# A change to a kernel

A Trainium2 kernel in Tile for eight cores. Each change is traced through the code before it is run; then its result is given, and at the end why.

## The inputs

From the reference program:

~~~python
kernel_name = 'mk_flamingo_gated_d1_seqx_r4_d4dccf'
~~~

The reference program's inputs, by name, type and shape, before any split over the cores:

~~~text
x: bfloat16 [4, 512, 512]
ctx_2048: bfloat16 [4, 1601, 512]
g_xattn: bfloat16 [1]
g_ffn: bfloat16 [1]
L0_ffn_w_gate: bfloat16 [512, 2048]
L0_ffn_w_up: bfloat16 [512, 2048]
L0_ffn_w_down: bfloat16 [2048, 512]
~~~

## The kernel

This version passes the check below.

~~~python
from contextlib import ExitStack
import numpy as np
import ml_dtypes
from concourse import bass, mybir
BF = mybir.dt.bfloat16
F32 = mybir.dt.float32
U16 = mybir.dt.uint16
ALU = mybir.AluOpType
ACT = mybir.ActivationFunctionType
ENG = mybir.EngineType
PSUM = bass.MemoryType.PSUM
SCALE = 1.0 / float(np.sqrt(32.0))
NKC = 13
def input_shard_spec():
    return {
        "x": (("core_a", "core_b"), None, None),
        "ctx_2048": (("core_a", "core_b"), None, None),
    }
def mask_table():
    p = np.arange(128)[:, None]
    pos = np.arange(128)
    loc = (3 - pos // 32) * 32 + pos % 32
    tabs = []
    for par in range(2):
        vis = lambda t: (p <= 2 * t[None, :] + par + 1).astype(np.float32)
        m = [np.tile(vis((loc + 32)[96:]), (1, 4)), np.tile(vis((loc - 32)[:96]), (1, 4)), np.tile(vis((loc - 96)[:32]), (1, 4))]
        tabs.append(np.concatenate(m, 1))
    return np.stack(tabs).astype(ml_dtypes.bfloat16)
def kernel(tc, ins, outs):
    nc = tc.nc
    x, ctx = ins["x"], ins["ctx_2048"]
    wg, wu, wd = ins["L0_ffn_w_gate"], ins["L0_ffn_w_up"], ins["L0_ffn_w_down"]
    out = outs[0]
    pid = nc.partition_id()
    par = nc.snap(pid % 2)
    table = nc.inline_tensor(mask_table(), name="masks")
    eye = nc.inline_tensor(np.eye(128, dtype=np.float32).astype(ml_dtypes.bfloat16), name="eye")
    with ExitStack() as es:
        one = es.enter_context(tc.tile_pool(name="one", bufs=1))
        ppool = es.enter_context(tc.tile_pool(name="pp", bufs=2))
        work = es.enter_context(tc.tile_pool(name="work", bufs=2))
        ps2 = es.enter_context(tc.tile_pool(name="ps2", bufs=2, space=PSUM))
        ps1 = es.enter_context(tc.tile_pool(name="ps1", bufs=1, space=PSUM))
        es.enter_context(tc.manual_schedule(engines={ENG.PE, ENG.Activation, ENG.DVE, ENG.SP}))
        xin = one.tile([128, 2, 2, 512], BF, name="xin")
        xv = x.rearrange("o (b a r two) d -> a r (o b) two d", b=2, a=4, two=2)
        C = one.tile([128, NKC, 512], BF, name="C")
        cv = ctx.rearrange("o s d -> (o s) d")
        ident = one.tile([128, 128], BF, name="ident")
        def load_x(eng, b, a):
            eng.dma_start(out=xin[32 * a:32 * a + 32, b], in_=xv[3 - a][:, b])
        def load_c(eng, a, b):
            eng.dma_start(out=C[:, a:b, :], in_=cv[a * 128:b * 128, :].rearrange("(k p) d -> p k d", p=128))
        load_x(nc.sync, 0, 0)
        load_x(nc.scalar, 0, 1)
        load_x(nc.sync, 0, 2)
        load_x(nc.scalar, 0, 3)
        load_c(nc.sync, 0, 2)
        nc.scalar.dma_start(out=ident[:], in_=eye[:])
        load_c(nc.sync, 2, 4)
        load_c(nc.scalar, 4, 6)
        cst = one.tile([128, 640], BF, name="cst")
        mh = one.tile([128, 1], F32, name="mh")
        nc.gpsimd.memset(mh[:], -0.5)
        zero = one.tile([128, 512], BF, name="zero")
        nc.vector.memset(zero[:], 0.0)
        warm2 = one.tile([128, 2], F32, name="warm2")
        nc.scalar.activation(warm2[:], zero[:, 0:2], ACT.Tanh)
        load_c(nc.sync, 6, 8)
        load_c(nc.sync, 8, 10)
        load_c(nc.sync, 10, 12)
        nc.gpsimd.memset(C[64:128, 12, :], 0.0)
        nc.sync.dma_start(out=C[:65, 12, :], in_=cv[1536:1601, :])
        for a in range(4):
            load_x(nc.sync, 1, a)
        nc.gpsimd.dma_start(out=cst[:], in_=table[:][bass.ds(par, 1)].rearrange("o p f -> (o p) f"))
        gx = one.tile([128, 2], BF, name="gx")
        nc.sync.dma_start(out=gx[:, 0:1], in_=ins["g_xattn"][:].partition_broadcast(128))
        nc.sync.dma_start(out=gx[:, 1:2], in_=ins["g_ffn"][:].partition_broadcast(128))
        Wg = one.tile([128, 4, 2048], BF, name="Wg")
        Wu = one.tile([128, 4, 2048], BF, name="Wu")
        Wd = one.tile([128, 4, 4, 512], BF, name="Wd")
        wgv = wg.rearrange("(k p) i -> p k i", p=128)
        wuv = wu.rearrange("(k p) i -> p k i", p=128)
        wdv = wd.rearrange("(s p c) d -> p s c d", p=128, c=4)
        for s in range(2):
            nc.sync.dma_start(out=Wg[:, 2 * s:2 * s + 2, :], in_=wgv[:, 2 * s:2 * s + 2, :])
            nc.sync.dma_start(out=Wu[:, 2 * s:2 * s + 2, :], in_=wuv[:, 2 * s:2 * s + 2, :])
        for s in range(2):
            nc.sync.dma_start(out=Wd[:, 2 * s:2 * s + 2], in_=wdv[:, 2 * s:2 * s + 2])
        V1 = one.tile([128, NKC, 16, 33], BF, name="V1")
        KT = one.tile([128, 4, NKC * 128], BF, name="KT")
        QT = one.tile([128, 4, 2, 4, 128], BF, name="QT")
        nc.vector.memset(QT[:], 0.0)
        nc.gpsimd.memset(V1[:, 0:12, :, 32:33], 1.0)
        nc.gpsimd.memset(V1[:, 12, :, 32:33], 0.0)
        nc.gpsimd.memset(V1[0:65, 12, :, 32:33], 1.0)
        P12 = [one.tile([128, 4, 128], BF, name=f"P12_{i}") for i in range(2)]
        tg = one.tile([128, 2], F32, name="tg")
        def v1_copy(k0, k1):
            nc.gpsimd.tensor_copy(V1[:, k0:k1, :, 0:32], C[:, k0:k1, :].rearrange("p k (h d) -> p k h d", d=32))
        def rsqrt(v, name):
            ve = work.tile([128, 1], F32, name=name + "e")
            nc.vector.tensor_scalar(out=ve[:], in0=v, scalar1=1e-5, scalar2=None, op0=ALU.add)
            r = work.tile([128, 1], F32, name=name + "r")
            rsqrt.last = nc.gpsimd.tensor_tensor(out=r[:], in0=ve[:], in1=mh[:], op=ALU.pow)
            return r
        def ln1(b):
            st = work.tile([128, 6], F32, name="st")
            mv = work.tile([128, 2], F32, name="mv")
            nc.vector.bn_stats(st[:], xin[:, b, bass.ds(par, 1), :].rearrange("p o d -> p (o d)"))
            nc.vector.bn_aggr(mv[:], st[:])
            r = rsqrt(mv[:, 1:2], f"ln1{b}")
            xn = work.tile([128, 512], BF, name="xn")
            nc.vector.tensor_scalar(out=xn[:], in0=xin[:, b, bass.ds(par, 1), :].rearrange("p o d -> p (o d)"), scalar1=mv[:, 0:1], scalar2=r[:, 0:1],
                                    op0=ALU.subtract, op1=ALU.mult)
            return xn
        def q_transposes(xn, pool, tag):
            tp = pool.tile([128, 4, 128], BF, name="tp", tag=tag)
            for k in range(4):
                nc.tensor.transpose(tp[:, k, :], xn[:, k * 128:(k + 1) * 128], ident[:])
            return tp
        def k_transposes(i):
            n = min(2, NKC - 2 * i)
            T = ps1.tile([128, 2, 4, 128], BF, name="T", tag="GU"[i % 2])
            for kk in range(n):
                for hc in range(4):
                    nc.tensor.transpose(T[:, kk, hc, :], C[:, 2 * i + kk, hc * 128:(hc + 1) * 128], ident[:])
            return T
        def k_evac(i, T, lo, hi, eng):
            n = min(2, NKC - 2 * i)
            src = T[:, 0:n, lo:hi].rearrange("p k c f -> p c k f")
            dst = KT[:, lo:hi, 2 * i * 128:(2 * i + n) * 128].rearrange("p c (k f) -> p c k f", k=n)
            if eng is nc.scalar:
                nc.scalar.copy(dst, src)
            else:
                eng.tensor_copy(dst, src)
        x1 = [one.tile([128, 512], F32, name=f"x1_{b}") for b in range(2)]
        st2 = [one.tile([128, 4, 6], F32, name=f"st2_{b}") for b in range(2)]
        rc = one.tile([128, 2, 16, 1], F32, name="rc")
        steps = [(b, hc, g) for b in range(2) for hc in range(4) for g in range((10 + 2 * b) // 2)]
        Ptile, AVtile = {}, {}
        def step_scores(t):
            b, hc, g = steps[t]
            last = 8 + 2 * b
            if g == 0:
                Ptile[b, hc] = ppool.tile([128, 12, 512], BF, name="P")
            P = Ptile[b, hc]
            S = ps2.tile([128, 2, 512], F32, name="S", tag="S")
            for h in range(2):
                k = 2 * g + h
                if k <= last:
                    nc.tensor.matmul(S[:, h, :], KT[:, hc, k * 128:(k + 1) * 128], QT[:, hc, b].rearrange("p j q -> p (j q)"),
                                     start=True, stop=True)
                else:
                    nc.tensor.matmul(S[:, h, 0:384], KT[:, hc, k * 128:(k + 1) * 128], QT[:, hc, b, :, 0:96],
                                     start=True, stop=True, skip_group_check=True)
                    nc.tensor.matmul(S[:, h, 384:512], KT[:, hc, (k + 1) * 128:(k + 2) * 128], QT[:, hc, b, :, 0:32],
                                     start=True, stop=True, skip_group_check=True)
            nc.scalar.activation(P[:, 2 * g:2 * g + 2, :], S[:], ACT.Exp, scale=SCALE)
            if 2 * g == last:
                pa = P[:, last].rearrange("p (h q) -> p h q", h=4)[:, :, 96:128]
                nc.vector.tensor_tensor(out=pa, in0=pa, in1=cst[:, 0:128].rearrange("p (h q) -> p h q", h=4), op=ALU.mult)
                pb = P[:, last + 1, 0:384]
                nc.vector.tensor_tensor(out=pb, in0=pb, in1=cst[:, 128:512], op=ALU.mult)
                z = P12[hc % 2]
                nc.vector.tensor_tensor(out=z[:, :, 0:32], in0=P[:, last + 1, 384:512].rearrange("p (h q) -> p h q", h=4),
                                        in1=cst[:, 512:640].rearrange("p (h q) -> p h q", h=4), op=ALU.mult)
        def step_values(t):
            b, hc, g = steps[t]
            last = 8 + 2 * b
            if g == 0:
                AVtile[b, hc] = ps2.tile([128, 4, 33], F32, name="AV")
            AV, P, z = AVtile[b, hc], Ptile[b, hc], P12[hc % 2]
            for k in (2 * g, 2 * g + 1) if 2 * g < last else (last, last + 1, last + 2):
                for hh in range(4):
                    n = 128
                    if k <= last:
                        lhs = P[:, k, hh * 128:(hh + 1) * 128]
                    elif k == last + 1:
                        lhs, n = P[:, k, hh * 96:(hh + 1) * 96], 96
                    else:
                        lhs = z[:, hh, :]
                    nc.tensor.matmul(AV[0:n, hh, :], lhs, V1[:, k, hc * 4 + hh, :], start=(k == 0 and hh == 0),
                                     stop=(k == last + 2), skip_group_check=True)
            if 2 * g == last:
                r = rc[:, b, hc * 4:hc * 4 + 4]
                nc.vector.reciprocal(r, AV[:, :, 32:33])
                o1 = work.tile([128, 4, 32], F32, name="o1")
                nc.vector.tensor_tensor(out=o1[:], in0=AV[:, :, 0:32], in1=r.to_broadcast([128, 4, 32]), op=ALU.mult)
                sl = slice(hc * 128, (hc + 1) * 128)
                nc.vector.scalar_tensor_tensor(out=x1[b][:, sl], in0=o1[:].rearrange("p h d -> p (h d)"), scalar=tg[:, 0:1],
                                               in1=xin[:, b, bass.ds(par, 1), sl].rearrange("p o d -> p (o d)"), op0=ALU.mult, op1=ALU.add)
                nc.vector.bn_stats(st2[b][:, hc, :], x1[b][:, sl])
        hT, hs = {}, {}
        def ffn_in(b):
            m2 = work.tile([128, 2], F32, name="m2")
            nc.vector.bn_aggr(m2[:], st2[b][:])
            r2 = rsqrt(m2[:, 1:2], "ln2")
            h2 = work.tile([128, 512], BF, name="h2")
            nc.vector.tensor_scalar(out=h2[:], in0=x1[b][:], scalar1=m2[:, 0:1], scalar2=r2[:, 0:1],
                                    op0=ALU.subtract, op1=ALU.mult)
            return h2
        def ffn_transpose(b, h2):
            tp = ps1.tile([128, 4, 128], BF, name="tp2", tag="G")
            for k in range(4):
                nc.tensor.transpose(tp[:, k, :], h2[:, k * 128:(k + 1) * 128], ident[:])
            hT[b] = work.tile([128, 4, 128], BF, name="hT")
            nc.vector.tensor_copy(hT[b][:], tp[:])
            hs[b] = work.tile([128, 4, 4, 128], BF, name="hs")
        def gate_up(b, s, wide, post):
            if wide:
                G = ps2.tile([128, 2, 4, 128], F32, name="Gw", tag="S")[:, 0]
                U = ps2.tile([128, 2, 4, 128], F32, name="Uw", tag="S")[:, 0]
            else:
                G = ps1.tile([128, 4, 128], F32, name="G", tag="G")[:]
                U = ps1.tile([128, 4, 128], F32, name="U", tag="U")[:]
            h = work.tile([128, 4, 128], BF, name="h")
            a = work.tile([128, 4, 128], BF, name="a")
            a1 = work.tile([128, 4, 128], F32, name="a1")
            th = work.tile([128, 4, 128], BF, name="th")
            M = work.tile([128, 2, 128], BF, name="M")
            m = work.tile([128, 2, 128], BF, name="m")
            t1 = work.tile([128, 2, 128], BF, name="t1")
            th2 = work.tile([128, 1, 128], BF, name="th2")
            ge = work.tile([128, 4, 128], BF, name="ge")
            silu = b == 1
            def p0():
                if silu:
                    nc.scalar.activation(a1[:], G, ACT.Silu)
                else:
                    nc.scalar.activation(th[:], G, ACT.Tanh, scale=0.5)
            def p1():
                if not silu:
                    nc.vector.scalar_tensor_tensor(out=a1[:], in0=th[:], scalar=1.0, in1=G, op0=ALU.add, op1=ALU.mult)
            def p2():
                nc.vector.tensor_tensor(out=h[:], in0=a1[:], in1=U, op=ALU.mult)
                if silu:
                    nc.scalar.activation(a[:], h[:], ACT.Abs)
                else:
                    nc.vector.tensor_scalar(out=a[:].bitcast(U16), in0=h[:].bitcast(U16), scalar1=0x7FFF, scalar2=None, op0=ALU.bitwise_and)
            def p3():
                nc.vector.tensor_tensor(out=M[:], in0=a[:, 0:2, :], in1=a[:, 2:4, :], op=ALU.max)
                nc.vector.tensor_tensor(out=m[:], in0=a[:, 0:2, :], in1=a[:, 2:4, :], op=ALU.min)
                nc.vector.tensor_tensor(out=t1[:, 0, :], in0=M[:, 0, :], in1=M[:, 1, :], op=ALU.min)
                nc.vector.tensor_tensor(out=t1[:, 1, :], in0=m[:, 0, :], in1=m[:, 1, :], op=ALU.max)
                nc.vector.tensor_tensor(out=th2[:, 0, :], in0=t1[:, 0, :], in1=t1[:, 1, :], op=ALU.max)
            def p4():
                nc.vector.tensor_tensor(out=ge[:], in0=a[:], in1=th2[:].to_broadcast([128, 4, 128]), op=ALU.is_ge)
                nc.vector.tensor_tensor(out=hs[b][:, s], in0=ge[:], in1=h[:], op=ALU.mult)
            for ps, W in ((G, Wg), (U, Wu)):
                for c in range(4):
                    for k in range(4):
                        nc.tensor.matmul(ps[:, c, :], W[:, k, 512 * s + c:512 * s + 512:4], hT[b][:, k, :],
                                         start=(k == 0), stop=(k == 3), skip_group_check=True)
                    if c == 3:
                        if W is Wg:
                            post("g", p0, p1)
                        else:
                            post("u", p2, p3, p4)
                    yield
        def down(b, Y, s, lo, hi):
            for c in range(4):
                nc.tensor.matmul(Y[:, lo:hi], hs[b][:, s, c, :], Wd[:, s, c, lo:hi], start=(s == 0 and c == 0), stop=(s == 3 and c == 3))
        def store(b, every, lo, hi):
            ov = out.rearrange("b (g a r two) d -> g a r b two d", g=2, a=4, two=2)
            for a in range(4):
                src = every[32 * a:32 * a + 32, :, 0:hi - lo].rearrange("p (b t) d -> p b t d", t=2)
                if hi - lo == 512:
                    nc.sync.dma_start(out=ov[b, 3 - a].rearrange("r b t d -> r b (t d)"), in_=src.rearrange("p b t d -> p b (t d)"))
                else:
                    for t, eng in enumerate((nc.sync, nc.scalar)):
                        eng.dma_start(out=ov[b, 3 - a][:, :, t, lo:hi], in_=src[:, :, t, :])
        wp = ps2.tile([128, 512], F32, name="wp", tag="S")
        for i in range(10):
            nc.tensor.matmul(wp[:], zero[:, 0:128], zero[:], start=True, stop=True)
        xn0 = ln1(0)
        ins0 = rsqrt.last.ins
        T = [k_transposes(0), k_transposes(1)]
        k_evac(0, T[0], 0, 1, nc.scalar)
        k_evac(0, T[0], 1, 4, nc.scalar)
        k_evac(1, T[1], 0, 1, nc.vector)
        k_evac(1, T[1], 1, 4, nc.scalar)
        tp = q_transposes(xn0, ps2, "AV")
        for j in range(4):
            r = slice(32 * j, 32 * j + 32)
            nc.vector.tensor_copy(QT[r, 0, 0, j, :], tp[r, 0])
        T2 = k_transposes(2)
        step_scores(0)
        step_scores(1)
        k_evac(2, T2, 0, 1, nc.vector)
        k_evac(2, T2, 1, 4, nc.vector)
        with tc.issue_after(ins0):
            for i in range(7):
                v1_copy(2 * i, min(2 * i + 2, NKC))
                if i == 3:
                    for q in P12:
                        nc.gpsimd.memset(q[:], 0.0)
        n = len(steps)
        late = None
        filler = iter(())
        h2 = {}
        agenda = {}
        now = [0]
        def post(kind, *fs):
            t = now[0]
            if kind == "g":
                agenda.setdefault(t + 1, []).append(fs[0])
                agenda.setdefault(t + 2, []).append(fs[1])
            else:
                for i, f in enumerate(fs):
                    agenda.setdefault(t + 2 + i, []).append(f)
        credit = 0.0
        for t in range(n):
            now[0] = t
            for f in agenda.pop(t, []):
                f()
            if t + 3 <= 6:
                Tn = k_transposes(t + 3)
                k_evac(t + 3, Tn, 0, 1, nc.vector)
                k_evac(t + 3, Tn, 1, 4, nc.vector)
            if t + 2 < n:
                step_scores(t + 2)
            if t == 0:
                for j in range(4):
                    r = slice(32 * j, 32 * j + 32)
                    nc.vector.tensor_copy(QT[r, 1:4, 0, j, :], tp[r, 1:4])
            if late is not None:
                step_values(late)
                late = None
            b, hc, g = steps[t]
            if 2 * g == 8 + 2 * b:
                late = t
            else:
                step_values(t)
            if t == 3:
                nc.scalar.activation(tg[:], gx[:], ACT.Tanh)
                nc.vector.tensor_scalar(out=tg[:, 1:2], in0=tg[:, 1:2], scalar1=0.5, scalar2=None, op0=ALU.mult)
            if t == 6:
                xn1 = ln1(1)
            if t == 9:
                tp = q_transposes(xn1, ps1, "U")
                for j in range(4):
                    r = slice(32 * j, 32 * j + 32)
                    nc.vector.tensor_copy(QT[r, :, 1, j, :], tp[r])
            if t == 21:
                h2[0] = ffn_in(0)
            if t == 24:
                ffn_transpose(0, h2[0])
                def fill0():
                    for s in range(3):
                        yield from gate_up(0, s, False, post)
                filler = fill0()
            if t >= 25:
                credit += 1.3
                while credit >= 1:
                    next(filler, None)
                    credit -= 1
        now[0] = n
        for _ in filler:
            pass
        step_values(late)
        h2[1] = ffn_in(1)
        for t in sorted(agenda):
            for f in agenda[t]:
                f()
        held = []
        def post1(kind, *fs):
            fs[0]()
            if kind == "g":
                fs[1]()
            else:
                for f in held:
                    f()
                held[:] = [fs[2]]
                fs[1]()
        def gu(b, s, wide):
            for _ in gate_up(b, s, wide, post1):
                pass
        Y0 = ps2.tile([128, 512], F32, name="Y0", tag="AV")
        gu(0, 3, True)
        down(0, Y0, 0, 0, 512)
        down(0, Y0, 1, 0, 512)
        ffn_transpose(1, h2[1])
        down(0, Y0, 2, 0, 512)
        gu(1, 0, False)
        down(0, Y0, 3, 0, 512)
        res0 = one.tile([128, 512], BF, name="res0")
        nc.vector.scalar_tensor_tensor(out=res0[:], in0=Y0[:], scalar=tg[:, 1:2], in1=x1[0][:], op0=ALU.mult, op1=ALU.add)
        every = [one.tile([128, 8, m], BF, name=f"every{i}") for i, m in enumerate((512, 256, 256))]
        with tc.collective(replica_groups=[list(range(8))], shared_outs=[e[:] for e in every], sems=3) as cc:
            def send(i, res):
                inc = cc.remote_dma_broadcast_einops(every[i][:], res, remote_sem=cc.sems[i], repeat="R p f -> S p R f")
                cc.wait_inc(cc.sems[i], inc, acquire=[every[i][:]])
            send(0, res0[:])
            store(0, every[0], 0, 512)
            tg2 = one.tile([128, 1], F32, name="tg2")
            nc.vector.tensor_scalar(out=tg2[:], in0=tg[:, 1:2], scalar1=2.0, scalar2=None, op0=ALU.mult)
            for s in range(1, 4):
                gu(1, s, s % 2 == 1)
            held[0]()
            Y1 = [ps2.tile([128, 512], F32, name=f"Y1{i}", tag="AV") for i in range(2)]
            for q in range(4):
                for i in range(2):
                    down(1, Y1[i], q, 256 * i, 256 * i + 256)
            res1 = one.tile([128, 2, 256], BF, name="res1")
            for i in range(2):
                sl = slice(256 * i, 256 * i + 256)
                nc.vector.scalar_tensor_tensor(out=res1[:, i], in0=Y1[i][:, sl], scalar=tg2[:, 0:1], in1=x1[1][:, sl], op0=ALU.mult, op1=ALU.add)
                send(1 + i, res1[:, i])
                store(1, every[1 + i], 256 * i, 256 * i + 256)
~~~

## The check

Each version is built for the chip and then run in the instruction-level simulator with its race detector on. The run must end, and the outputs must be finite and agree with the reference within bounds. A version can fail by a data race, a semaphore race, a deadlock, NaN or inf, wrong values, a read of memory that it has not written, or a refusal by the build. The simulator fills memory that was never written with NaN and refuses most reads of bytes that still belong to an earlier tile. Tile gives a tile its slot at its first write; tiles of one tag take their slots in the order in which the code first writes them, while other ready work may be reordered; a deadlock over slots is found when the kernel is built.

## Change 1, to the kernel above

~~~diff
--- before.py
+++ after.py
@@ -19,11 +19,10 @@
 def mask_table():
     p = np.arange(128)[:, None]
     pos = np.arange(128)
-    loc = (3 - pos // 32) * 32 + pos % 32
     tabs = []
     for par in range(2):
         vis = lambda t: (p <= 2 * t[None, :] + par + 1).astype(np.float32)
-        m = [np.tile(vis((loc + 32)[96:]), (1, 4)), np.tile(vis((loc - 32)[:96]), (1, 4)), np.tile(vis((loc - 96)[:32]), (1, 4))]
+        m = [np.tile(vis((pos + 32)[:32]), (1, 4)), np.tile(vis((pos - 32)[32:]), (1, 4)), np.tile(vis((pos - 96)[96:]), (1, 4))]
         tabs.append(np.concatenate(m, 1))
     return np.stack(tabs).astype(ml_dtypes.bfloat16)
 def kernel(tc, ins, outs):
@@ -43,20 +42,17 @@
         ps1 = es.enter_context(tc.tile_pool(name="ps1", bufs=1, space=PSUM))
         es.enter_context(tc.manual_schedule(engines={ENG.PE, ENG.Activation, ENG.DVE, ENG.SP}))
         xin = one.tile([128, 2, 2, 512], BF, name="xin")
-        xv = x.rearrange("o (b a r two) d -> a r (o b) two d", b=2, a=4, two=2)
+        xv = x.rearrange("o (b p two) d -> p (o b) two d", b=2, two=2)
         C = one.tile([128, NKC, 512], BF, name="C")
         cv = ctx.rearrange("o s d -> (o s) d")
         ident = one.tile([128, 128], BF, name="ident")
-        def load_x(eng, b, a):
-            eng.dma_start(out=xin[32 * a:32 * a + 32, b], in_=xv[3 - a][:, b])
+        def load_x(eng, b):
+            eng.dma_start(out=xin[:, b], in_=xv[:, b])
         def load_c(eng, a, b):
             eng.dma_start(out=C[:, a:b, :], in_=cv[a * 128:b * 128, :].rearrange("(k p) d -> p k d", p=128))
-        load_x(nc.sync, 0, 0)
-        load_x(nc.scalar, 0, 1)
-        load_x(nc.sync, 0, 2)
-        load_x(nc.scalar, 0, 3)
+        load_x(nc.sync, 0)
+        nc.scalar.dma_start(out=ident[:], in_=eye[:])
         load_c(nc.sync, 0, 2)
-        nc.scalar.dma_start(out=ident[:], in_=eye[:])
         load_c(nc.sync, 2, 4)
         load_c(nc.scalar, 4, 6)
         cst = one.tile([128, 640], BF, name="cst")
@@ -71,8 +67,7 @@
         load_c(nc.sync, 10, 12)
         nc.gpsimd.memset(C[64:128, 12, :], 0.0)
         nc.sync.dma_start(out=C[:65, 12, :], in_=cv[1536:1601, :])
-        for a in range(4):
-            load_x(nc.sync, 1, a)
+        load_x(nc.sync, 1)
         nc.gpsimd.dma_start(out=cst[:], in_=table[:][bass.ds(par, 1)].rearrange("o p f -> (o p) f"))
         gx = one.tile([128, 2], BF, name="gx")
         nc.sync.dma_start(out=gx[:, 0:1], in_=ins["g_xattn"][:].partition_broadcast(128))
@@ -95,7 +90,7 @@
         nc.gpsimd.memset(V1[:, 0:12, :, 32:33], 1.0)
         nc.gpsimd.memset(V1[:, 12, :, 32:33], 0.0)
         nc.gpsimd.memset(V1[0:65, 12, :, 32:33], 1.0)
-        P12 = [one.tile([128, 4, 128], BF, name=f"P12_{i}") for i in range(2)]
+        PZ = [one.tile([128, 2, 4, 128], BF, name=f"PZ{i}") for i in range(2)]
         tg = one.tile([128, 2], F32, name="tg")
         def v1_copy(k0, k1):
             nc.gpsimd.tensor_copy(V1[:, k0:k1, :, 0:32], C[:, k0:k1, :].rearrange("p k (h d) -> p k h d", d=32))
@@ -153,35 +148,28 @@
                     nc.tensor.matmul(S[:, h, :], KT[:, hc, k * 128:(k + 1) * 128], QT[:, hc, b].rearrange("p j q -> p (j q)"),
                                      start=True, stop=True)
                 else:
-                    nc.tensor.matmul(S[:, h, 0:384], KT[:, hc, k * 128:(k + 1) * 128], QT[:, hc, b, :, 0:96],
+                    nc.tensor.matmul(S[:, h, 0:384], KT[:, hc, k * 128:(k + 1) * 128], QT[:, hc, b, :, 32:128],
                                      start=True, stop=True, skip_group_check=True)
-                    nc.tensor.matmul(S[:, h, 384:512], KT[:, hc, (k + 1) * 128:(k + 2) * 128], QT[:, hc, b, :, 0:32],
+                    nc.tensor.matmul(S[:, h, 384:512], KT[:, hc, (k + 1) * 128:(k + 2) * 128], QT[:, hc, b, :, 96:128],
                                      start=True, stop=True, skip_group_check=True)
             nc.scalar.activation(P[:, 2 * g:2 * g + 2, :], S[:], ACT.Exp, scale=SCALE)
             if 2 * g == last:
-                pa = P[:, last].rearrange("p (h q) -> p h q", h=4)[:, :, 96:128]
-                nc.vector.tensor_tensor(out=pa, in0=pa, in1=cst[:, 0:128].rearrange("p (h q) -> p h q", h=4), op=ALU.mult)
-                pb = P[:, last + 1, 0:384]
-                nc.vector.tensor_tensor(out=pb, in0=pb, in1=cst[:, 128:512], op=ALU.mult)
-                z = P12[hc % 2]
-                nc.vector.tensor_tensor(out=z[:, :, 0:32], in0=P[:, last + 1, 384:512].rearrange("p (h q) -> p h q", h=4),
-                                        in1=cst[:, 512:640].rearrange("p (h q) -> p h q", h=4), op=ALU.mult)
+                hq = lambda ap: ap.rearrange("p (h q) -> p h q", h=4)
+                pa = hq(P[:, last])[:, :, 0:32]
+                z = PZ[hc % 2]
+                nc.vector.tensor_tensor(out=pa, in0=pa, in1=hq(cst[:, 0:128]), op=ALU.mult)
+                nc.vector.tensor_tensor(out=z[:, 0, :, 32:128], in0=hq(P[:, last + 1, 0:384]), in1=hq(cst[:, 128:512]), op=ALU.mult)
+                nc.vector.tensor_tensor(out=z[:, 1, :, 96:128], in0=hq(P[:, last + 1, 384:512]), in1=hq(cst[:, 512:640]), op=ALU.mult)
         def step_values(t):
             b, hc, g = steps[t]
             last = 8 + 2 * b
             if g == 0:
                 AVtile[b, hc] = ps2.tile([128, 4, 33], F32, name="AV")
-            AV, P, z = AVtile[b, hc], Ptile[b, hc], P12[hc % 2]
+            AV, P, z = AVtile[b, hc], Ptile[b, hc], PZ[hc % 2]
             for k in (2 * g, 2 * g + 1) if 2 * g < last else (last, last + 1, last + 2):
                 for hh in range(4):
-                    n = 128
-                    if k <= last:
-                        lhs = P[:, k, hh * 128:(hh + 1) * 128]
-                    elif k == last + 1:
-                        lhs, n = P[:, k, hh * 96:(hh + 1) * 96], 96
-                    else:
-                        lhs = z[:, hh, :]
-                    nc.tensor.matmul(AV[0:n, hh, :], lhs, V1[:, k, hc * 4 + hh, :], start=(k == 0 and hh == 0),
+                    lhs = P[:, k, hh * 128:(hh + 1) * 128] if k <= last else z[:, k - last - 1, hh, :]
+                    nc.tensor.matmul(AV[:, hh, :], lhs, V1[:, k, hc * 4 + hh, :], start=(k == 0 and hh == 0),
                                      stop=(k == last + 2), skip_group_check=True)
             if 2 * g == last:
                 r = rc[:, b, hc * 4:hc * 4 + 4]
@@ -193,10 +181,11 @@
                                                in1=xin[:, b, bass.ds(par, 1), sl].rearrange("p o d -> p (o d)"), op0=ALU.mult, op1=ALU.add)
                 nc.vector.bn_stats(st2[b][:, hc, :], x1[b][:, sl])
         hT, hs = {}, {}
-        def ffn_in(b):
+        def ffn_stats(b):
             m2 = work.tile([128, 2], F32, name="m2")
             nc.vector.bn_aggr(m2[:], st2[b][:])
-            r2 = rsqrt(m2[:, 1:2], "ln2")
+            return m2, rsqrt(m2[:, 1:2], "ln2")
+        def ffn_in(b, m2, r2):
             h2 = work.tile([128, 512], BF, name="h2")
             nc.vector.tensor_scalar(out=h2[:], in0=x1[b][:], scalar1=m2[:, 0:1], scalar2=r2[:, 0:1],
                                     op0=ALU.subtract, op1=ALU.mult)
@@ -242,9 +231,10 @@
             def p3():
                 nc.vector.tensor_tensor(out=M[:], in0=a[:, 0:2, :], in1=a[:, 2:4, :], op=ALU.max)
                 nc.vector.tensor_tensor(out=m[:], in0=a[:, 0:2, :], in1=a[:, 2:4, :], op=ALU.min)
-                nc.vector.tensor_tensor(out=t1[:, 0, :], in0=M[:, 0, :], in1=M[:, 1, :], op=ALU.min)
-                nc.vector.tensor_tensor(out=t1[:, 1, :], in0=m[:, 0, :], in1=m[:, 1, :], op=ALU.max)
-                nc.vector.tensor_tensor(out=th2[:, 0, :], in0=t1[:, 0, :], in1=t1[:, 1, :], op=ALU.max)
+                eng = nc.gpsimd if silu and s < 3 else nc.vector
+                eng.tensor_tensor(out=t1[:, 0, :], in0=M[:, 0, :], in1=M[:, 1, :], op=ALU.min)
+                eng.tensor_tensor(out=t1[:, 1, :], in0=m[:, 0, :], in1=m[:, 1, :], op=ALU.max)
+                eng.tensor_tensor(out=th2[:, 0, :], in0=t1[:, 0, :], in1=t1[:, 1, :], op=ALU.max)
             def p4():
                 nc.vector.tensor_tensor(out=ge[:], in0=a[:], in1=th2[:].to_broadcast([128, 4, 128]), op=ALU.is_ge)
                 nc.vector.tensor_tensor(out=hs[b][:, s], in0=ge[:], in1=h[:], op=ALU.mult)
@@ -263,14 +253,13 @@
             for c in range(4):
                 nc.tensor.matmul(Y[:, lo:hi], hs[b][:, s, c, :], Wd[:, s, c, lo:hi], start=(s == 0 and c == 0), stop=(s == 3 and c == 3))
         def store(b, every, lo, hi):
-            ov = out.rearrange("b (g a r two) d -> g a r b two d", g=2, a=4, two=2)
-            for a in range(4):
-                src = every[32 * a:32 * a + 32, :, 0:hi - lo].rearrange("p (b t) d -> p b t d", t=2)
-                if hi - lo == 512:
-                    nc.sync.dma_start(out=ov[b, 3 - a].rearrange("r b t d -> r b (t d)"), in_=src.rearrange("p b t d -> p b (t d)"))
-                else:
-                    for t, eng in enumerate((nc.sync, nc.scalar)):
-                        eng.dma_start(out=ov[b, 3 - a][:, :, t, lo:hi], in_=src[:, :, t, :])
+            ov = out.rearrange("b (g p two) d -> g p b two d", g=2, two=2)[b]
+            src = every.rearrange("p (b t) d -> p b t d", t=2)
+            if hi - lo == 512:
+                nc.sync.dma_start(out=ov.rearrange("p b t d -> p b (t d)"), in_=src.rearrange("p b t d -> p b (t d)"))
+            else:
+                for t, eng in enumerate((nc.sync, nc.scalar)):
+                    eng.dma_start(out=ov[:, :, t, lo:hi], in_=src[:, :, t, :])
         wp = ps2.tile([128, 512], F32, name="wp", tag="S")
         for i in range(10):
             nc.tensor.matmul(wp[:], zero[:, 0:128], zero[:], start=True, stop=True)
@@ -294,7 +283,7 @@
             for i in range(7):
                 v1_copy(2 * i, min(2 * i + 2, NKC))
                 if i == 3:
-                    for q in P12:
+                    for q in PZ:
                         nc.gpsimd.memset(q[:], 0.0)
         n = len(steps)
         late = None
@@ -344,7 +333,7 @@
                     r = slice(32 * j, 32 * j + 32)
                     nc.vector.tensor_copy(QT[r, :, 1, j, :], tp[r])
             if t == 21:
-                h2[0] = ffn_in(0)
+                h2[0] = ffn_in(0, *ffn_stats(0))
             if t == 24:
                 ffn_transpose(0, h2[0])
                 def fill0():
@@ -352,7 +341,7 @@
                         yield from gate_up(0, s, False, post)
                 filler = fill0()
             if t >= 25:
-                credit += 1.3
+                credit += 1.45
                 while credit >= 1:
                     next(filler, None)
                     credit -= 1
@@ -360,11 +349,19 @@
         for _ in filler:
             pass
         step_values(late)
-        h2[1] = ffn_in(1)
+        m2, r2 = ffn_stats(1)
         for t in sorted(agenda):
             for f in agenda[t]:
                 f()
+        h2[1] = ffn_in(1, m2, r2)
         held = []
+        later = []
+        def post0(kind, *fs):
+            if kind == "g":
+                fs[0]()
+                fs[1]()
+            else:
+                later.extend(fs)
         def post1(kind, *fs):
             fs[0]()
             if kind == "g":
@@ -374,16 +371,20 @@
                     f()
                 held[:] = [fs[2]]
                 fs[1]()
-        def gu(b, s, wide):
-            for _ in gate_up(b, s, wide, post1):
+        def gu(b, s, wide, post):
+            for _ in gate_up(b, s, wide, post):
                 pass
         Y0 = ps2.tile([128, 512], F32, name="Y0", tag="AV")
-        gu(0, 3, True)
+        gu(0, 3, True, post0)
+        nc.scalar.activation(warm2[:], zero[:, 0:2], ACT.Silu)
         down(0, Y0, 0, 0, 512)
+        ffn_transpose(1, h2[1])
+        for f in later:
+            f()
         down(0, Y0, 1, 0, 512)
-        ffn_transpose(1, h2[1])
+        gu(1, 0, False, post1)
         down(0, Y0, 2, 0, 512)
-        gu(1, 0, False)
+        gu(1, 1, True, post1)
         down(0, Y0, 3, 0, 512)
         res0 = one.tile([128, 512], BF, name="res0")
         nc.vector.scalar_tensor_tensor(out=res0[:], in0=Y0[:], scalar=tg[:, 1:2], in1=x1[0][:], op0=ALU.mult, op1=ALU.add)
@@ -393,11 +394,11 @@
                 inc = cc.remote_dma_broadcast_einops(every[i][:], res, remote_sem=cc.sems[i], repeat="R p f -> S p R f")
                 cc.wait_inc(cc.sems[i], inc, acquire=[every[i][:]])
             send(0, res0[:])
-            store(0, every[0], 0, 512)
+            store(0, every[0][:], 0, 512)
             tg2 = one.tile([128, 1], F32, name="tg2")
             nc.vector.tensor_scalar(out=tg2[:], in0=tg[:, 1:2], scalar1=2.0, scalar2=None, op0=ALU.mult)
-            for s in range(1, 4):
-                gu(1, s, s % 2 == 1)
+            for s in range(2, 4):
+                gu(1, s, s % 2 == 1, post1)
             held[0]()
             Y1 = [ps2.tile([128, 512], F32, name=f"Y1{i}", tag="AV") for i in range(2)]
             for q in range(4):
@@ -408,4 +409,4 @@
                 sl = slice(256 * i, 256 * i + 256)
                 nc.vector.scalar_tensor_tensor(out=res1[:, i], in0=Y1[i][:, sl], scalar=tg2[:, 0:1], in1=x1[1][:, sl], op0=ALU.mult, op1=ALU.add)
                 send(1 + i, res1[:, i])
-                store(1, every[1 + i], 256 * i, 256 * i + 256)
+                store(1, every[1 + i][:], 256 * i, 256 * i + 256)
~~~

### Trace

1. Inventory, in diff order.
 - `mask_table`: `loc` removed, slices `[:32]`, `[32:]`, `[96:]`.
 - `xv`, `load_x`: one DMA per `b` into `xin[:, b]`; `ident` load moves one place.
 - `P12` [128,4,128] becomes `PZ` [128,2,4,128], two tiles.
 - `step_scores`: QT columns 32:128 and 96:128; the masked products of `last+1` and `last+2` go to `z`.
 - `step_values`: `lhs` is always 128 wide, AV always all rows.
 - `ffn_in` split into `ffn_stats` plus `ffn_in`.
 - `p3`: `t1`, `th2` on GpSimd when `silu and s < 3`.
 - `store`: one DMA, or two, in place of four or eight.
 - `credit` 1.3 to 1.45; `post0`/`later`; a Silu into `warm2`; the tail reordered, `gu(1,1)` before `send(0)`.

2. Token order. Partition p of `xin[:, b]` now holds tokens 256b+2p and 256b+2p+1. `(b p two)` gives 2·128·2 = 512 tokens per row. `xv[:, b]` is [128,2,512], as is `xin[:, b]`. `store` uses `(g p two)` with `[b]` selecting g, leaving [128, 4, 2, 512]; `every` [128,8,512] splits to [128,4,2,512]. The merge `(t d)` is contiguous on both sides. For the halves, `ov[:, :, t, lo:hi]` is [128,4,256], against `src[:, :, t, :]` [128,4,256]. Input and output orders agree, and the residual uses the same `xin` rows.

3. Masks. Old position sets by query number loc were: chunk `last`, loc 0..31 with loc+32; `last+1`, loc 32..127 with loc-32; `last+2`, loc 96..127 with loc-96. New: pos 0..31 with pos+32, 32..127 with pos-32, 96..127 with pos-96. The same (query, mask) pairs. Widths 4·32+4·96+4·32 = 640, matching `cst`. Does restricting `last+1` to queries 32 and up lose a visible key? Query 31 at par 1 has bound 2·(-1)+2 = 0, so key p=0 of that chunk is omitted; the old columns omitted it too (its first 96 positions hold loc 32..127 only). The numbers are therefore equal to the version known to agree with the reference.

4. Score columns. `S[:, h, 0:384]` receives heads × 96 queries from 32:128, `S[:, h, 384:512]` heads × 32 from 96:128. Together they fill all 512 columns, so Exp reads nothing unwritten. Both matmuls have `start=True` in one bank; the Trainium skill's PSUM page states that the first-matmul flag clears bits and not data, and neither accumulates, so the first 384 columns survive.

5. `z`. `z[:, 0, :, 32:128]` is [128,4,96] from `hq(P[:, last+1, 0:384])` [128,4,96] times `cst[:, 128:512]`; `z[:, 1, :, 96:128]` is [128,4,32]. Values read `z[:, k-last-1, hh, :]`: index 0 for last+1, 1 for last+2. Who writes columns 0:32 of half 0 and 0:96 of half 1? `for q in PZ: nc.gpsimd.memset(q[:], 0.0)`, emitted ahead of the main loop. The first masked step is t=4, emitted by `step_scores(t + 2)` at trip 2, so the overlap orders memset before product. Later heads and b=1 write the same columns, so zeros persist. Zero rows in lhs add zero to AV rows that the old code left out.

6. AV group. `start` is true only at k=0, hh=0; that output covers all partitions, so the other heads' columns find clear bits and overwrite, then accumulate. Chunk `last+1` with 128 rows lands on columns already set by k=0. Correct sums.

7. Space. PZ adds 2 KiB per partition; `one` is about 131 KB, `pp` 24 KB, `work` about 32 KB: some 187 KB under 208 KiB. PSUM: S 2×2 banks, AV 2, G and U 1 each, eight in all, unchanged.

8. Faster filler. Calls per trip from t=25 accumulate 1,2,4,5,7,8,10,11,13,14,15,17,18,20,21,23,24 at t=41. G of s=0 posts at t=27, p0 28, p1 29; U posts at 30, p2 32. G of s=1 is first written at t=31, after p1; U of s=1 at call 13, t=33, after p2 at 32. G of s=2, call 17, t=36, after p1 at 35; U call 21, t=39, after p2 at 38. U of s=2 posts at 41: p2 at 43, p3 and p4 at 44 and 45, run by the sorted leftover loop. Every release is emitted ahead of the reuse.

9. Tail. `m2, r2` are written before the agenda leftovers, which take no `m2` or `ln2` tile; `h2[1]` follows. `gu(0,3,True,post0)` runs p0, p1 and stores p2..p4 in `later`. PE then does `down(0,…,0)`, transposes of `h2[1]`. Could PE and DVE wait on one another? DVE order is h2[1], p1(0,3), hT[1] copy, p2..p4(0,3), then p2(1,0). Each waits only on PE work emitted earlier; `down(0,Y0,1)` needs an agenda p4, `down(0,Y0,3)` needs p4(0,3) from `later`. No cycle. `tp2` takes tag G after p1 of s=2 read it.

10. S tag. `gu(1,1,True)` reuses slots of Gw, Uw (0,3). Their readers p1 and p2 are emitted earlier, so both are released. Y0 and the two Y1 share AV's two slots; the second Y1 follows the `res0` read of Y0.

11. GpSimd `p3`. Operands are bf16 `M`, `m`, `t1`, `th2` in SBUF, so the ban on PSUM for that engine does not bite. Each core works on its own 16 partitions, and Tile places the cross-engine waits. Slots: `th2` (1,2) needs p4(1,0), emitted during u of (1,1); `t1` (1,3) on DVE needs Pool's p3(1,1). Could Pool sit behind a remote wait forever? The engine of `cc.wait_inc` is not printed; but the data of `send(0)` on every core depends only on local work up to `res0`, and p3(1,2) is local, so likely neither order forms a cross-core cycle.

12. `held`: after gu(1,0) p4(1,0) waits; gu(1,1) runs it, gu(1,2) runs p4(1,1), gu(1,3) p4(1,2), final `held[0]()` p4(1,3). All four `hs[1]` slices exist before `down(1,…)`.

13. `warm2` is written twice on ACT and never read; `zero` still lives in its own slot. Nothing depends on it.

14. Weighing. No fault was followed to a failure. The riskiest access is the full-width read of `z`, closed by `nc.gpsimd.memset(q[:], 0.0)` over `PZ`; next is the Pool chain in `p3`, closed by Tile's waits and two slots per tag. The forecast is that the version will pass.

Verdict before the run: it passes the check (chance of passing: 88 in 100).

### Result

The version was refused by the build.

~~~text
AssertionError: tensor_tensor on nc.gpsimd: min with in0 dt.bfloat16, in1 dt.bfloat16 and out dt.bfloat16 has no Pool-engine datapath: with a floating-point out the Pool engine runs only pow, or add, subtract and mult on floating-point inputs (neuron-cc: NCC_IBIR766 "the Pool engine only supports pow/add/subtract/mult for float TensorTensor", or NCC_IXCG966 / NCC_IXCG083 when in0 is a 32- or 64-bit integer); use nc.vector.tensor_tensor
~~~

## Trying a fix

The message refuses a `tensor_tensor` on `nc.gpsimd` with op min and bfloat16 `in0`, `in1` and `out`: for a floating-point output the Pool engine has only pow, add, subtract and mult. The change added `eng = nc.gpsimd if silu and s < 3 else nc.vector` in `p3`. With `b == 1`, `silu` is true, so from `gu(1, 0, False, post1)` onward the first `eng` call, the min of `M[:, 0, :]` and `M[:, 1, :]` into `t1[:, 0, :]`, goes to Pool. The two max calls below it are the same slip, since max is not in that list either. The repair must put all three selections on an engine that has them; VectorE runs them for every other slice. The one other Pool `tensor_tensor`, in `rsqrt`, is an allowed pow.

~~~diff
--- before.py
+++ after.py
@@ -232,8 +232,7 @@
                 nc.vector.tensor_tensor(out=M[:], in0=a[:, 0:2, :], in1=a[:, 2:4, :], op=ALU.max)
                 nc.vector.tensor_tensor(out=m[:], in0=a[:, 0:2, :], in1=a[:, 2:4, :], op=ALU.min)
-                eng = nc.gpsimd if silu and s < 3 else nc.vector
-                eng.tensor_tensor(out=t1[:, 0, :], in0=M[:, 0, :], in1=M[:, 1, :], op=ALU.min)
-                eng.tensor_tensor(out=t1[:, 1, :], in0=m[:, 0, :], in1=m[:, 1, :], op=ALU.max)
-                eng.tensor_tensor(out=th2[:, 0, :], in0=t1[:, 0, :], in1=t1[:, 1, :], op=ALU.max)
+                nc.vector.tensor_tensor(out=t1[:, 0, :], in0=M[:, 0, :], in1=M[:, 1, :], op=ALU.min)
+                nc.vector.tensor_tensor(out=t1[:, 1, :], in0=m[:, 0, :], in1=m[:, 1, :], op=ALU.max)
+                nc.vector.tensor_tensor(out=th2[:, 0, :], in0=t1[:, 0, :], in1=t1[:, 1, :], op=ALU.max)
             def p4():
                 nc.vector.tensor_tensor(out=ge[:], in0=a[:], in1=th2[:].to_broadcast([128, 4, 128]), op=ALU.is_ge)
~~~

All min and max calls of `p3` run on VectorE, as before the change, so the refusal cannot recur. No tile, slot or value changes, and program order on VectorE already places `p3` before its `p4`. The remaining risk is a second fault hidden behind the build refusal: the `(b p two)` layout, the full-width `z`, or the reordered tail. Shapes, slot releases and the eight PSUM banks come out consistent on a recount, so a pass is likely. Chance of passing: 91 in 100.

The patched version passed the check.

The run confirms that with the three calls of `p3` on `nc.vector` the build accepts the kernel, and that the simulator then finds no race and no wrong value; it was not run on a chip. The patch cures the fault. It gives up one part of the change, the move of these calls to GpSimd for three slices of `b == 1`; the rest of the change stays. No other printed Pool call needs mending.

## Why change 1 failed

The deciding rule comes from the build's message: what an engine can run depends on the operation together with its dtypes, and for a `tensor_tensor` with a floating-point output the Pool engine has neither min nor max, wherever the operands lie. Before the change these three lines were issued on `nc.vector` for both values of `b` and for each `s`, so no min or max was ever asked of GpSimd.

On a chip. The build refuses this version, so no program exists and nothing reaches a chip.

The trace in hindsight. Step 11 went wrong. It wrote that `p3`'s operands "are bf16 `M`, `m`, `t1`, `th2` in SBUF, so the ban on PSUM for that engine does not bite", then moved on to waits and slots. It tested memory space and never asked whether the engine has `ALU.min` and `ALU.max` for bf16, although the operand dtypes stood in the same sentence. Step 14 repeated the error when it called the Pool chain in `p3` "closed by Tile's waits and two slots per tag": waits and slots do not make an operation legal on an engine.

The printed code gave a hint and no proof. The only GpSimd arithmetic in the kernel before the change is `ALU.pow` in `rsqrt`, and every min and max there is issued on `nc.vector`. The list of permitted operations is in the message. The Trainium skill's GPSIMD Engine Reference recommends VectorE over GPSIMD for elementwise max, and the reason it gives is the speed of two-input operations.

The riskiest access named in step 14, the full-width read of `z`, also stands in the patched version, which passes.

To carry over. When a change moves a `tensor_tensor` to `nc.gpsimd`, check the operation together with its dtypes as well as the memory: by the build's message, a floating-point output there allows only pow, or add, subtract and mult on floating-point inputs, so min and max are refused.
